# A change to a kernel

A Trainium2 kernel in raw Bass. Each change is traced through the code before it is run; then its result is given, and at the end why.

## The inputs

From the reference program:

~~~python
kernel_name = 'mk_flamingo_gated_d2_seqx_r8_f6c735'
~~~

The reference program's inputs, by name, type and shape:

~~~text
x: float32 [32, 64, 256]
ctx_512: float32 [32, 64, 64]
g_xattn: float32 [2]
g_ffn: float32 [2]
L0_xattn_q_norm_w: float32 [256]
L0_xattn_k_norm_w: float32 [64]
L0_xattn_w_out: float32 [256, 256]
L0_ffn_router_scale: float32 [256]
L0_ffn_gate_w: float32 [256, 8]
L0_ffn_gate_up: float32 [8, 256, 512]
L0_ffn_down: float32 [8, 256, 256]
L0_ffn_per_expert_scale: float32 [8]
L1_xattn_Wq: float32 [2048, 256]
L1_xattn_w_kc_q: float32 [16, 128, 192]
L1_xattn_w_kc_kv: float32 [16, 128, 64]
L1_xattn_W_qr: float32 [16, 192, 64]
L1_xattn_W_kr: float32 [16, 64, 64]
L1_xattn_Wo: float32 [256, 2048]
L1_ffn_gate_w: float32 [256, 768]
L1_ffn_up_w: float32 [256, 768]
L1_ffn_down_w: float32 [768, 256]
L1_ffn_gate_scale: float32 [768]
L1_ffn_up_scale: float32 [768]
L1_ffn_down_scale: float32 [256]
~~~

## The kernel

This version passes the check below. Parts that the changes do not touch are left out, as marked.

~~~python
import concourse.bass as bass
from concourse import mybir
from contextlib import ExitStack
FP32 = mybir.dt.float32
F32R = mybir.dt.float32r
BF16 = mybir.dt.bfloat16
I32 = mybir.dt.int32
U32 = mybir.dt.uint32
ALU = mybir.AluOpType
ACT = mybir.ActivationFunctionType
AX = mybir.AxisListType
B, S, C, DCTX = 32, 64, 256, 64
P = 128
NT = B * S // P
NBLK, TPB = NT // 4, 4
BT = TPB * P
CT = C // P
H, HD, KVH = 16, 16, 4
NE, ED = 8, 256
KD, DCQ, R = 128, 192, 64
# ... lines 21 to 30 left out
class Link:
    def __init__(self, eng, sem, base=0):
        self.eng, self.sem, self.base, self.n = eng, sem, base, 0
    def __call__(self, ins):
        ins.then_inc(self.sem, 1)
        self.n += 1
        self.eng.wait_ge(self.sem, self.base + self.n)
def rsqrt(nc, link, y, v, tmp):
    link(nc.vector.tensor_scalar(tmp.bitcast(I32), v.bitcast(I32), 1, None, ALU.logical_shift_right))
    estimate = 0x5F3759DF - (3 << 23) - (1 << 31)
    link(nc.vector.tensor_scalar(y.bitcast(I32), tmp.bitcast(I32), -1.0, float(estimate), ALU.mult, ALU.add))
    for i in range(3):
        link(nc.vector.scalar_tensor_tensor(tmp, v, 4.0 ** (3 - i), y, ALU.mult, ALU.mult))
        link(nc.vector.tensor_tensor(tmp, tmp, y, ALU.mult))
        link(nc.vector.scalar_tensor_tensor(y, tmp, -3.0, y, ALU.add, ALU.mult))
def split_passes(hi, lo):
    return ((hi[0], hi[1]), (lo[0], hi[1]), (hi[0], lo[1]))
def ln_rstd(nc, g, link, second_eps=None):
    bn, mean, var, d = g["bn"], g["mean"][:], g["var"][:], g["ta"][:, 0]
    link(nc.vector.tensor_tensor(d, bn[:, :, 1], bn[:, :, 4], ALU.subtract))
    link(nc.vector.tensor_tensor(var, bn[:, :, 2], bn[:, :, 5], ALU.add))
    nc.vector.tensor_tensor(mean, bn[:, :, 1], bn[:, :, 4], ALU.add)
# ... lines 53 to 55 left out
    link(nc.vector.scalar_tensor_tensor(var, d, 0.25, var, ALU.mult, ALU.add))
    v = g["ta"]
    if second_eps is None:
        link(nc.vector.tensor_scalar(v[:, 0], var, LN_EPS, None, ALU.add))
        rsqrt(nc, link, g["r"][:, 0], v[:, 0], g["tb"][:, 0])
    else:
        nc.vector.tensor_scalar(v[:, 0], var, LN_EPS, None, ALU.add)
        link(nc.vector.tensor_scalar(v[:, 1], var, 1.0 + second_eps, LN_EPS * second_eps, ALU.mult, ALU.add))
        rsqrt(nc, link, g["r"][:], v[:], g["tb"][:])
        link(nc.vector.tensor_tensor(v[:, 0], v[:, 0], g["r"][:, 0], ALU.mult))
        link(nc.vector.tensor_tensor(g["r2"][:], v[:, 0], g["r"][:, 1], ALU.mult))
def stack_kernel(nc, a, out):
    top = ExitStack()
    def scope(stack, phase=""):
        def sb(name, shape, dt=FP32):
            return stack.enter_context(nc.sbuf_tensor(phase + name, shape, dt))
        def pb(name, shape, dt=FP32):
            return stack.enter_context(nc.psum_tensor(phase + name, shape, dt))
        def sem(name):
            return stack.enter_context(nc.semaphore(phase + name))
        return sb, pb, sem
    with top:
        sb, _, _ = scope(top)
        g = {
            "x": sb("x_res", [P, NT, C]),
            "const": sb("const", [P, C_MASK]),
            "kvr": sb("kv_roped_dup", [P, B, DCTX]),
            "mhi": sb("m_hi", [P, CT, H * DCTX], F32R),
# ... lines 84 to 91 stand in the diff
            "dsg": sb("ffn_down_scale", [P, C]),
            "bn": sb("bn_stats", [P, NT, 6]),
            "mean": sb("mean", [P, NT]),
            "var": sb("variance", [P, NT]),
            "r": sb("rstd", [P, 2, NT]),
            "r2": sb("second_rstd", [P, NT]),
            "ta": sb("small_a", [P, 2, NT]),
            "tb": sb("small_b", [P, 2, NT]),
        }
        with ExitStack() as es:
            sbm, _, _ = scope(es)
            g["whi"] = sbm("moe_hi", [P, NE, 1536], F32R)
            g["wlo"] = sbm("moe_lo", [P, NE, 1536], F32R)
            with ExitStack() as es0:
# ... lines 106 to 108 left out
                g["kr"] = sb0("k_roped", [P, NT, DCTX])
# ... lines 110 to 124 left out
def setup_phase(nc, a, g, sb, pb, sem):
    ident = g["const"][:, C_ID:C_ID + P]
    ctx = sb("ctx_tok", [P, NT, DCTX])
    kn = sb("k_normed", [P, NT, DCTX])
    rk = sb("k_rstd", [P, NT])
    ms = sb("k_mean_sq", [P, NT])
    tmp = sb("newton", [P, NT])
    kt1 = sb("k_cos", [P, NT, DCTX])
    kt2 = sb("k_sin", [P, NT, DCTX])
# ... lines 134 to 140 left out
    gw = sb("router_w", [P, CT, NE])
    rsc = sb("router_scale", [P, CT])
    mask = sb("mask", [P, 512])
    ps_w = pb("ps_woutT", [P, 512])
# ... lines 145 to 148 left out
    with nc.Block() as block:
# ... lines 150 to 158 left out
        def _(act):
# ... lines 160 to 170 left out
            act.dma_start(gw[:], a["L0_ffn_gate_w"].rearrange("(t p) e -> p t e", p=P)).then_inc(s_small, 16)
# ... lines 172 to 180 left out
            act.activation(g["woutT"][:], ps_w[:], ACT.Copy)
# ... lines 182 to 184 left out
        def _(pe):
            pe.wait_ge(s_const, 16)
            pe.wait_ge(s_wo, 4 * 16)
            for g2 in range(2):
                for ot in range(2):
                    last = nc.tensor.transpose(ps_w[:, (2 * g2 + ot) * P:(2 * g2 + ot + 1) * P],
                                               wout[:, ot, g2 * P:(g2 + 1) * P], ident)
            last.then_inc(s_wt, 1)
        @block.vector
        def _(dve):
            link = Link(dve, s_v)
            dve.wait_ge(s_ctx, 16)
            link(nc.vector.tensor_tensor(kn[:], ctx[:], ctx[:], ALU.mult))
            link(nc.vector.tensor_reduce(ms[:], kn[:], AX.X, ALU.add))
            link(nc.vector.tensor_scalar(ms[:], ms[:], 1.0 / DCTX, RMS_EPS, ALU.mult, ALU.add))
# ... lines 200 to 203 left out
            for w, nh, cw, sw in ((qw, H, g["cqw"], g["sqw"]), (kw, KVH, ckw, skw)):
# ... lines 205 to 209 left out
            nc.vector.tensor_tensor(kt1[:], kn[:], bc(ckw[:], 1, NT), ALU.mult)
            k4, s4 = (v.rearrange("p t (h d) -> p t h d", d=HD) for v in (kn[:], kt2[:]))
            w4 = bc(skw[:].rearrange("p (h d) -> p h d", d=HD), 1, NT)
            nc.vector.tensor_tensor(s4[:, :, :, 0:8], k4[:, :, :, 8:16], w4[:, :, :, 0:8], ALU.mult)
            link(nc.vector.tensor_tensor(s4[:, :, :, 8:16], k4[:, :, :, 0:8], w4[:, :, :, 8:16], ALU.mult))
            link(nc.vector.tensor_tensor(g["kr"][:], kt1[:], kt2[:], ALU.add))
            nc.vector.tensor_copy(g["identb"][:], ident)
# ... lines 217 to 222 left out
            dve.wait_ge(s_small, 8 * 16)
            link(last)
            for t in range(CT):
                nc.vector.tensor_scalar(gw[:, t], gw[:, t], rsc[:, t:t + 1], float(C) ** -0.5,
# ... lines 227 to 234 stand in the diff
            ln_rstd(nc, g, link, RMS_EPS)
        @block.gpsimd
        def _(pool):
            link = Link(pool, s_g)
# ... lines 239 to 242 left out
            link(nc.gpsimd.tensor_tensor(g["kvr"][:, :, 0:32], g["ctxdup"][:, :, 32:64], bc(sin1[:, 0:32], 1, B), ALU.mult))
            link(nc.gpsimd.tensor_tensor(g["kvr"][:, :, 32:64], g["ctxdup"][:, :, 0:32], bc(sin1[:, 32:64], 1, B), ALU.mult))
            link(nc.gpsimd.tensor_tensor(g["kvr"][:], kv1[:], g["kvr"][:], ALU.add))
def attn0_phase(nc, a, g, sb, pb, sem):
    ident = g["const"][:, C_ID:C_ID + P]
    VW = HD + 1
    HH = H // 2
# ... lines 250 to 255 left out
    kbd = sb("k_blockdiag", [P, 4, 4, S])
    pr_ = sb("probs", [P, H, S])
    pT = sb("probsT", [P, H // 2, P])
    vbd = sb("v_blockdiag", [P, 2, KVH, 2 * VW])
    on = sb("heads_out", [P, H, HD])
    oT = sb("heads_outT", [P, 2, P])
    mx = sb("score_max", [P, H])
    rec = sb("sum_recip", [P, H])
    stage = sb("moe_stage", [P, 1536])
    ps_s = pb("ps_scores", [P, 2, 512])
    ps_pT = pb("ps_probsT", [P, H // 2, P])
    ps_qk = pb("ps_qkT", [P, 4, P])
    ps_o = pb("ps_heads", [P, 512])
    ps_oT = pb("ps_headsT", [P, 512])
    ps_y = pb("ps_y", [P, 512])
    pso = ps_o[:, 0:H * VW]
# ... lines 272 to 278 left out
    with nc.Block() as block:
        @block.sync
        def _(sp):
# ... lines 282 to 289 left out
            with sp.Fori(1, NE) as e:
# ... lines 291 to 293 left out
        def _(pool):
# ... lines 295 to 300 left out
            def repeat_k(t, first=False):
                if not first:
# ... lines 303 to 305 left out
            def values(t, first=False):
                if not first:
                    pool.wait_ge(s_pv, t)
                dst = vbd[:].rearrange("p b g (h w) -> p (b g) h w", w=VW)[:, :, :, 0:HD]
                src = g["ctxdup"][:, bass.ds(2 * t, 2), :].rearrange("p b (g d) -> p (b g) d", d=HD)
                nc.gpsimd.tensor_tensor(dst, bc(src, 2, 2), bc(bc(half, 1, 2 * KVH), 3, HD), ALU.mult).then_inc(s_vb, 1)
            def expert(e):
                pool.wait_ge(s_whi, e + 1)
                nc.gpsimd.tensor_tensor(g["wlo"][:, e, :], stage[:], g["whi"][:, e, :].bitcast(FP32),
                                        ALU.subtract).then_inc(s_wlo, 1)
            ones = vbd[:].rearrange("p b g (h w) -> p (b g) h w", w=VW)[:, :, :, HD]
            nc.gpsimd.tensor_copy(ones, bc(half, 1, 2 * KVH)).then_inc(s_v0, 1)
            repeat_k(0, first=True)
# ... lines 319 to 321 left out
            def step(t, first=False):
                repeat_k(t + 2)
                rotate(t + 2)
                values(t, first)
            step(0, first=True)
# ... lines 327 to 336 left out
        def _(dve):
            def rope_norm(t):
                nc.vector.tensor_scalar(qn[:], g["x"][:, t, :], g["mean"][:, bass.ds(t, 1)], g["r"][:, 1, bass.ds(t, 1)],
                                        ALU.subtract, ALU.mult).then_inc(s_qn, 1)
                dve.wait_ge(s_qn, t + 1)
                nc.vector.tensor_tensor(qc[:], qn[:], g["cqw"][:], ALU.mult).then_inc(s_qc, 1)
            def rope_sum(t, first=False):
                dve.wait_ge(s_qc, t + 1)
                dve.wait_ge(s_rot, 2 * (t + 1))
                if not first:
                    dve.wait_ge(s_qkT, t)
                nc.vector.tensor_tensor(qr[:], qc[:], qs[:], ALU.add).then_inc(s_qr, 1)
            def shift(t, j):
# ... lines 350 to 353 left out
                hs = slice(HH * j, HH * (j + 1))
                sv = ps_s[:, j].rearrange("p (h k) -> p h k", k=S)
                nc.vector.tensor_reduce(mx[:, hs], sv, AX.X, ALU.max).then_inc(s_mx, 1)
                dve.wait_ge(s_mx, n)
                nc.vector.tensor_tensor(pr_[:, hs], sv, bc(mx[:, hs], 2, S), ALU.subtract).then_inc(s_sh, 1)
# ... lines 359 to 364 left out
            def residual(t):
                dve.wait_ge(s_y, t + 1)
                nc.vector.scalar_tensor_tensor(g["x"][:, t, :], ps_y[:, 0:C], g["tg"][:, 0:1], g["x"][:, t, :],
                                               ALU.mult, ALU.add).then_inc(s_x, 1)
# ... lines 369 to 395 left out
        def _(act):
# ... lines 397 to 408 left out
            def probsT(t):
                act.wait_ge(s_pT, t + 1)
                nc.scalar.activation(pT[:], ps_pT[:], ACT.Copy).then_inc(s_pTe, 1)
            def headsT(t):
                act.wait_ge(s_oT, t + 1)
                nc.scalar.activation(oT[:], ps_oT[:, 0:2 * P], ACT.Copy).then_inc(s_oTe, 1)
            def expert(e):
                act.wait_ge(s_wl, 32 * (e + 1))
                nc.scalar.activation(g["whi"][:, e, :], stage[:], ACT.Copy).then_inc(s_whi, 1)
# ... lines 418 to 430 left out
            step(0, first=True)
# ... lines 432 to 439 left out
            step(15, scores=False, keys=False)
            headsT(15)
        @block.tensor
        def _(pe):
            def qkT(t):
# ... lines 445 to 447 left out
                for c in range(2):
                    nc.tensor.transpose(ps_qk[:, c], qr[:, c * P:(c + 1) * P], ident)
                for c in range(2):
                    last = nc.tensor.transpose(ps_qk[:, 2 + c], kr[:, c * P:(c + 1) * P], ident)
                last.then_inc(s_qkT, 1)
            def scores(t):
                pe.wait_ge(s_qkE, t + 1)
                for g2 in range(2):
                    nc.tensor.matmul(ps_s[:, g2], g["identb"][:], g["maskb"][:], start=True, stop=False,
                                     skip_group_check=True)
                    for b2 in range(2):
                        for ct in range(2):
                            o = ct * 256
                            last = nc.tensor.matmul(ps_s[64 * b2:64 * b2 + 64, g2, o:o + 256],
                                                    qT[64 * g2:64 * g2 + 64, ct, 64 * b2:64 * b2 + 64],
                                                    kbd[64 * g2:64 * g2 + 64, 2 * ct + b2],
                                                    start=False, stop=True, skip_group_check=True)
                    last.then_inc(s_sc, 1)
            def probsT(t):
                pe.wait_ge(s_pr, 2 * t + 2)
                for q in range(H // 2):
                    last = nc.tensor.transpose(ps_pT[:, q], pr_[:, 2 * q:2 * q + 2].rearrange("p h k -> p (h k)"), ident)
                last.then_inc(s_pT, 1)
            def heads(t):
                pe.wait_ge(s_pTe, t + 1)
                pe.wait_ge(s_vb, t + 1)
                for b2 in range(2):
                    for q in range(H // 2):
                        kvh = 2 * ((q // 2) % 2) + q // 4
                        last = nc.tensor.matmul(pso[64 * b2:64 * b2 + 64, q * 2 * VW:(q + 1) * 2 * VW],
                                                pT[:, q, 64 * b2:64 * b2 + 64], vbd[:, b2, kvh],
                                                start=True, stop=True)
                last.then_inc(s_pv, 1)
            def headsT(t):
                pe.wait_ge(s_on, t + 1)
                ov = on[:].rearrange("p (c h) d -> p c (h d)", c=2)
                for c in range(2):
                    last = nc.tensor.transpose(ps_oT[:, c * P:(c + 1) * P], ov[:, c], ident)
# ... lines 486 to 491 left out
            def step(t, first=False, next_scores=True, keys=True):
                probsT(t)
                if not first:
                    headsT(t - 1)
                if next_scores:
                    scores(t + 1)
                if not first:
# ... lines 499 to 504 left out
            scores(0)
            qkT(1)
            step(0, first=True)
            with pe.Fori(1, NT - 2) as t:
                step(t)
            step(NT - 2, keys=False)
            step(NT - 1, next_scores=False, keys=False)
            headsT(NT - 1)
            project(NT - 1)
def moe_phase(nc, a, g, sb, pb, sem):
    ident = g["const"][:, C_ID:C_ID + P]
    y = sb("y", [P, TPB, C])
    yhi = sb("yT_hi", [P, CT, BT], F32R)
    ylo = sb("yT_lo", [P, CT, BT], F32R)
    gl = sb("gelu", [P, 2, BT])
    ac = sb("act", [P, 2, BT])
    ahi = sb("act_hi", [P, 2, 2, BT], F32R)
    alo = sb("act_lo", [P, 2, 2, BT], F32R)
    lg = sb("logits", [P, TPB, NE])
    pb_ = sb("router_probs", [P, TPB, NE])
# ... lines 525 to 530 left out
    c0 = sb("comb0", [P, TPB, NE])
    c1 = sb("comb1", [P, TPB, NE])
    comb = sb("comb", [P, TPB, NE])
# ... lines 534 to 545 left out
    ps_g = [pb(f"ps_gate{f}", [P, BT]) for f in range(2)]
    ps_u = [pb(f"ps_up{f}", [P, BT]) for f in range(2)]
    ps_t = pb("ps_yT", [P, CT, BT])
    ps_d = pb("ps_down", [P, TPB, C])
    s_v = sem("dve_step")
    s_yn, s_yt, s_yh, s_yl = sem("y_normed"), sem("y_transposed"), sem("y_hi"), sem("y_lo")
    s_lg, s_rx, s_re = sem("logits_ready"), sem("router_shifted"), sem("router_exp")
    s_gu, s_gl, s_ac, s_ah, s_al = sem("gate_up_ready"), sem("gelu_ready"), sem("act_ready"), sem("act_hi"), sem("act_lo")
# ... lines 554 to 560 stand in the diff
        @block.sync
        def _(sp):
            def load(gr):
                hs = bass.ds(GH * gr, GH)
                hk = bass.ds(KD * GH * gr, KD * GH)
                sp.dma_start(wkcq[:], a["L1_xattn_w_kc_q"][hs].rearrange("h k q -> k h q")).then_inc(s_wl, 16)
                for t in range(2):
                    src = a["L1_xattn_W_qr"][hs, 96 * t:96 * t + 96, :].rearrange("h q r -> q h r")
                    sp.dma_start(wqr[:, t], src).then_inc(s_wl, 16)
                sp.dma_start(wkr[:], a["L1_xattn_W_kr"][hs].rearrange("h d r -> d h r")).then_inc(s_wl, 16)
                src = a["L1_xattn_Wq"].rearrange("(h k) c -> k h c", k=KD)[:, hs, :]
                sp.dma_start(wq[:], src).then_inc(s_wl, 16)
                sp.dma_start(wkv[:], a["L1_xattn_w_kc_kv"][hs].rearrange("h k d -> k h d")).then_inc(s_wl, 16)
                src = a["L1_xattn_Wo"].rearrange("(t o) n -> o t n", o=P)[:, :, hk]
                sp.dma_start(wo[:], src).then_inc(s_wl, 16)
# ... lines 576 to 580 left out
        def _(dve):
            def normed(k):
                for u in range(TPB):
                    t = TPB * k + u
                    nc.vector.tensor_scalar(y[:, u], g["x"][:, t, :], g["mean"][:, bass.ds(t, 1)], g["r"][:, 0, bass.ds(t, 1)],
                                            ALU.subtract, ALU.mult).then_inc(s_yn, 1)
            def low(k):
                dve.wait_ge(s_yh, k + 1)
                nc.vector.tensor_tensor(ylo[:], ps_t[:], yhi[:].bitcast(FP32), ALU.subtract).then_inc(s_yl, 1)
            def shift(k):
# ... lines 591 to 601 stand in the diff
                link(nc.vector.tensor_tensor(pb_[:], pb_[:], bc(m4[:], 2, NE), ALU.mult))
                dve.sem_inc(s_pw, 1)
                for u in range(TPB):
                    last = nc.vector.max(top8[:, u], pb_[:, u])
                link(last)
                link(nc.vector.tensor_tensor(s4[:], top8[:, :, 0], top8[:, :, 1], ALU.add))
# ... lines 608 to 613 left out
                link(nc.vector.reciprocal(m4[:], s4[:]))
                link(nc.vector.tensor_tensor(tw[:], top8[:, :, 0:2], bc(m4[:], 2, 2), ALU.mult))
                iota = bc(g["const"][:, C_IOTA:C_IOTA + NE], 1, TPB)
                for c, j in ((c0, 0), (c1, 1)):
# ... lines 618 to 624 stand in the diff
            def mix(k, e):
                for u in range(TPB):
                    t = TPB * k + u
                    if u % 2 == 0:
                        dve.wait_ge(s_dn, 2 * NE * k + (2 * e + u // 2 + 1))
                    if e:
                        dve.wait_ge(s_mix, TPB * NE * k + (TPB * (e - 1) + u + 1))
                    nc.vector.scalar_tensor_tensor(g["x"][:, t, :], ps_d[:, u], comb[:, u, e:e + 1], g["x"][:, t, :],
                                                   ALU.mult, ALU.add).then_inc(s_mix, 1)
            def statistics(k):
                for u in range(TPB):
                    t = TPB * k + u
                    dve.wait_ge(s_mix, TPB * NE * k + (TPB * (NE - 1) + u + 1))
                    nc.vector.bn_stats(g["bn"][:, t, :], g["x"][:, t, :])
            def products(k, e):
                n = MT * k + (e + 1)
                if e == 0:
                    dve.wait_ge(s_mt, n)
                    nc.vector.tensor_copy(kcqT, ps_t[0:96].rearrange("p t (h k) -> p t h k", h=GH)).then_inc(s_me, 1)
                elif e == 1:
                    dve.wait_ge(s_mt, n)
                    nc.vector.tensor_copy(a1T[:], ps_t[:, 0, 0:2 * KD].rearrange("p (h k) -> p h k", h=2)).then_inc(s_me, 1)
                elif e == 3:
                    dve.wait_ge(s_mt, n)
                    nc.vector.tensor_copy(a2[:], ps_t[:, :, 0:2 * DCTX].rearrange("p h (q d) -> p h q d", q=2)).then_inc(s_me, 1)
                elif e == 4:
                    dve.wait_ge(s_me, ME * k + 6)
                    nc.vector.tensor_tensor(g["mlo"][:, :, bass.ds(k * 256, 256)], ps_t[:, 0].rearrange("p (t n) -> p t n", t=CT),
                                            g["mhi"][:, :, bass.ds(k * 256, 256)].bitcast(FP32),
                                            ALU.subtract).then_inc(s_me, 1)
            def act_(k, e, f):
                m = 2 * NE * k + (2 * e + f + 1)
                if not isinstance(m, int):
                    m = dve.snap(m)
                dve.wait_ge(s_gl, m)
                nc.vector.tensor_tensor(ac[:, f], gl[:, f], ps_u[f][:], ALU.mult).then_inc(s_ac, 1)
                dve.wait_ge(s_ah, m)
                nc.vector.tensor_tensor(alo[:, e % 2, f], ac[:, f], ahi[:, e % 2, f].bitcast(FP32),
                                        ALU.subtract).then_inc(s_al, 1)
            def block_(k, last=False):
                for e in range(NE - 1):
                    act_(k, e + 1, 0)
                    act_(k, e + 1, 1)
                    if e == NE - 2 and not last:
# ... lines 669 to 673 left out
                if last:
                    mix(k, NE - 1)
                else:
                    shift(k + 1)
                    act_(k + 1, 0, 0)
                    router(k + 1)
                    act_(k + 1, 0, 1)
                    mix(k, NE - 1)
                statistics(k)
                if not last:
                    weights(k + 1)
# ... lines 685 to 694 stand in the diff
            block_(NBLK - 1, last=True)
        @block.scalar
        def _(act):
            def high(k):
                act.wait_ge(s_yt, k + 1)
                nc.scalar.activation(yhi[:], ps_t[:], ACT.Copy).then_inc(s_yh, 1)
            def router(k):
                act.wait_ge(s_rx, k + 1)
                nc.scalar.activation(pb_[:], lg[:], ACT.Exp).then_inc(s_re, 1)
            def products(k, e):
                n = MT * k + (e + 1)
                if e == 1:
                    act.wait_ge(s_mt, n)
                    nc.scalar.activation(krT[:], ps_t[:, 1, 0:2 * DCTX], ACT.Copy).then_inc(s_me, 1)
                elif e == 2:
                    act.wait_ge(s_mt, n)
                    nc.scalar.activation(woT, ps_t[:].rearrange("p t (h c) -> p (t h) c", h=2), ACT.Copy).then_inc(s_me, 1)
                elif e == 4:
                    act.wait_ge(s_mt, n)
                    nc.scalar.activation(g["pm"][:, bass.ds(k * 2, 2), :], ps_t[:, 1].rearrange("p (t n) -> p t n", t=2), ACT.Copy)
                    nc.scalar.activation(g["mhi"][:, :, bass.ds(k * 256, 256)], ps_t[:, 0].rearrange("p (t n) -> p t n", t=CT),
                                         ACT.Copy).then_inc(s_me, 1)
            def act_(k, e):
                for f in range(2):
                    m = 2 * NE * k + (2 * e + f + 1)
                    if not isinstance(m, int):
                        m = act.snap(m)
                    act.wait_ge(s_gu, m)
                    nc.scalar.activation(gl[:, f], ps_g[f][:], ACT.Gelu).then_inc(s_gl, 1)
                    act.wait_ge(s_ac, m)
                    nc.scalar.activation(ahi[:, e % 2, f], ac[:, f], ACT.Copy).then_inc(s_ah, 1)
            def block_(k, last=False):
                for e in range(NE - 1):
                    act_(k, e + 1)
                    products(k, e)
                if not last:
                    high(k + 1)
# ... lines 732 to 739 stand in the diff
        @block.tensor
        def _(pe):
            whi, wlo = g["whi"], g["wlo"]
            def yT(k):
                for u in range(TPB):
                    pe.wait_ge(s_yn, TPB * k + (u + 1))
                    for c in range(CT):
                        last = nc.tensor.transpose(ps_t[:, c, u * P:(u + 1) * P], y[:, u, c * P:(c + 1) * P], ident)
                last.then_inc(s_yt, 1)
# ... lines 749 to 759 stand in the diff
                    if not first:
                        pe.wait_ge(s_ac, 2 * NE * k + 2 * (e - 1) + (f + 1))
                    for ps, o in ((ps_g[f], f * P), (ps_u[f], ED + f * P)):
                        for j, (w, yy) in enumerate(split_passes((whi, yhi), (wlo, ylo))):
                            for c in range(CT):
                                last = nc.tensor.matmul(ps[:], w[:, e, c * 512 + o:c * 512 + o + P], yy[:, c],
                                                        start=(j + c == 0), stop=(j == 2 and c == 1))
                    last.then_inc(s_gu, 1)
            def down(k, e, first=False):
                pe.wait_ge(s_al, 2 * NE * k + 2 * (e + 1))
                for u in range(TPB):
                    if not first and u % 2 == 0:
                        pe.wait_ge(s_mix, TPB * NE * k + TPB * (e - 1) + (u + 2))
                    for j, (w, aa) in enumerate(split_passes((whi, ahi), (wlo, alo))):
# ... lines 774 to 776 left out
                                                    start=(j + f == 0), stop=(j == 2 and f == 1))
                    if u % 2:
                        last.then_inc(s_dn, 1)
            def products(k, e):
                heads = [(h, h // 2, h % 2) for h in range(GH)]
                if e == 0:
                    pe.wait_ge(s_wl, 16 * LOADS * (k + 1))
                    for t in range(2):
                        for h in range(GH):
                            last = nc.tensor.transpose(ps_t[0:96, t, h * KD:(h + 1) * KD],
                                                       wkcq[:, h, 96 * t:96 * t + 96], ident)
                elif e == 1:
                    pe.wait_ge(s_me, ME * k + 1)
                    for h, pr, h2 in heads:
                        for t in range(2):
                            nc.tensor.matmul(ps_t[64 * h2:64 * h2 + 64, 0, pr * KD:(pr + 1) * KD],
                                                    wqr[:, t, h], kcqT[:, t, h], start=(t == 0), stop=(t == 1))
                    for pr in range(2):
                        last = nc.tensor.transpose(ps_t[:, 1, pr * DCTX:(pr + 1) * DCTX],
                                                   wkr[:, 2 * pr:2 * pr + 2, :].rearrange("p h r -> p (h r)"),
                                                   ident[0:DCTX, 0:DCTX])
                elif e == 2:
                    pe.wait_ge(s_me, ME * k + 3)
                    for h in range(GH):
                        for ot in range(2):
                            o = (h % 2) * C + ot * P
                            last = nc.tensor.transpose(ps_t[:, h // 2, o:o + P], wo[:, ot, h * KD:(h + 1) * KD], ident)
                elif e == 3:
                    pe.wait_ge(s_me, ME * k + 4)
                    for h, pr, h2 in sorted(heads, key=lambda v: v[2]):
                        last = nc.tensor.matmul(ps_t[:, h2, pr * DCTX:(pr + 1) * DCTX], a1T[64 * h2:64 * h2 + 64, pr],
                                                krT[64 * h2:64 * h2 + 64, pr], start=True, stop=True)
                elif e == 4:
                    pe.wait_ge(s_me, ME * k + 5)
                    for h, pr, h2 in heads:
                        nc.tensor.matmul(ps_t[64 * h2:64 * h2 + 64, 1, pr * C:(pr + 1) * C], wkv[:, h], woT[:, h],
                                         start=True, stop=True)
                    for ct in range(CT):
                        for h, pr, h2 in heads:
                            o = (ct * GH + h) * DCTX
                            last = nc.tensor.matmul(ps_t[:, 0, o:o + DCTX], wq[:, h, ct * P:(ct + 1) * P], a2[:, h2, pr],
# ... lines 818 to 821 left out
            def block_(k, first=False, last=False):
                for e in range(NE):
                    if e + 1 < NE:
                        up(k, e + 1)
                        products(k, e)
                    elif not last:
                        logits(k + 1)
                        up(k + 1, 0)
                    if e == NE - 2 and not last:
                        pe.wait_ge(s_me, ME * (k + 1))
# ... lines 832 to 839 stand in the diff
            block_(NBLK - 1, last=True)
def attn1_phase(nc, a, g, sb, pb, sem):
    ident = g["const"][:, C_ID:C_ID + P]
    NP = H // 2
    HH = H // 2
# ... lines 845 to 853 stand in the diff
    mx = sb("score_max", [P, H])
    sm = sb("prob_sum", [P, H])
    rec = sb("sum_recip", [P, H])
    raw = sb("ffn_raw", [P, 3 * 1536])
    QN = 3 * 1536 // NBLK
    p2 = sb("power_of_two", [P, QN])
    rnd = sb("rounded", [P, QN])
    ps_s = pb("ps_scores", [P, 2, 512])
# ... lines 862 to 872 stand in the diff
                                   sem("ctx_in_sbuf"), sem("y_ready"))
    s_x, s_yf = sem("x_updated"), sem("y_bank_free")
    QSTEPS = 6
    with nc.Block() as block:
        @block.sync
        def _(sp):
            for j, (name, t) in enumerate((("L1_ffn_gate_w", 2), ("L1_ffn_up_w", 2), ("L1_ffn_down_w", 6))):
# ... lines 880 to 882 left out
        def _(pool):
            half = g["const"][:, C_HALF:C_HALF + 2]
            def keys(t, u, first=False):
                if not first:
                    pool.wait_ge(s_c, t - (TPB - 1))
# ... lines 888 to 893 stand in the diff
                for u in range(TPB):
                    keys(TPB * k + u, u)
        @block.vector
        def _(dve):
            def const_or_snap(n):
                return n if isinstance(n, int) else dve.snap(n)
            def normed(k):
                for u in range(TPB):
                    t = TPB * k + u
                    nc.vector.tensor_scalar(y[:, u], g["x"][:, t, :], g["mean"][:, bass.ds(t, 1)], g["r"][:, 0, bass.ds(t, 1)],
                                            ALU.subtract, ALU.mult).then_inc(s_yn, 1)
            def low(k):
                dve.wait_ge(s_yh, k + 1)
                nc.vector.tensor_tensor(ylo[:], ps_c[:], yhi[:].bitcast(FP32), ALU.subtract).then_inc(s_yl, 1)
            def ffn_weights(k):
                link = Link(dve, s_q8, k * QSTEPS)
# ... lines 910 to 912 left out
                link(nc.vector.tensor_tensor(rnd[:], w, p2[:], ALU.add))
                link(nc.vector.tensor_tensor(rnd[:], rnd[:], p2[:], ALU.subtract))
                link(nc.vector.tensor_scalar(p2[:], rnd[:], OVERFLOW, 0.0, ALU.mult, ALU.mult))
                link(nc.vector.tensor_tensor(g["wq8"][:, bass.ds(k * QN, QN)], rnd[:], p2[:], ALU.add))
                assert link.n == QSTEPS
            def shift(t, j):
                n = const_or_snap(2 * t + (j + 1))
                hs = slice(HH * j, HH * (j + 1))
                sv = ps_s[:, j].rearrange("p (h k) -> p h k", k=S)
# ... lines 922 to 924 left out
                nc.vector.tensor_tensor(z[:, hs], sv, bc(mx[:, hs], 2, S), ALU.subtract).then_inc(s_sh, 1)
            def normalise(t, j):
                n = const_or_snap(2 * t + (j + 1))
                hs = slice(HH * j, HH * (j + 1))
                dve.wait_ge(s_ex, n)
                nc.vector.tensor_reduce(sm[:, hs], z[:, hs], AX.X, ALU.add).then_inc(s_sum, 1)
# ... lines 931 to 933 left out
                nc.vector.tensor_tensor(z[:, hs], z[:, hs], bc(rec[:, hs], 2, S), ALU.mult).then_inc(s_pr, 1)
            def residual(t):
                n = const_or_snap(t + 1)
                dve.wait_ge(s_y, n)
                nc.vector.scalar_tensor_tensor(g["x"][:, t, :], ps_y[:, 0:C], g["tg"][:, 1:2], g["x"][:, t, :],
                                               ALU.mult, ALU.add).then_inc(s_x, 1)
# ... lines 940 to 951 left out
                            normalise(t + 1, j)
                    residual(t)
                    if u == 1 and not last:
                        normed(k + 1)
# ... lines 956 to 961 stand in the diff
            for j in range(2):
                shift(0, j)
                normalise(0, j)
            with dve.Fori(0, NBLK - 1) as k:
# ... lines 966 to 968 left out
        def _(act):
            def high(k):
                act.wait_ge(s_yt, k + 1)
                nc.scalar.activation(yhi[:], ps_c[:], ACT.Copy).then_inc(s_yh, 1)
# ... lines 973 to 982 stand in the diff
            def exps(t, j):
                act.wait_ge(s_sh, 2 * t + (j + 1))
                hs = slice(HH * j, HH * (j + 1))
                nc.scalar.activation(z[:, hs], z[:, hs], ACT.Exp).then_inc(s_ex, 1)
            def ctxT(t):
                act.wait_ge(s_c, t + 1)
                nc.scalar.activation(cT[:].rearrange("p q b s -> p b q s"), ps_c[:].rearrange("p b (q s) -> p b q s", q=NP),
                                     ACT.Copy).then_inc(s_ce, 1)
            def block_(k, last=False):
                for u in range(TPB):
# ... lines 993 to 995 left out
                    if u == 2 and not last:
                        high(k + 1)
                    if u == 3 and not last:
                        queries(k + 1)
# ... lines 1000 to 1015 stand in the diff
        @block.tensor
        def _(pe):
            def yT(k):
                for u in range(TPB):
                    pe.wait_ge(s_yn, TPB * k + (u + 1))
                    for c in range(CT):
                        last = nc.tensor.transpose(ps_c[:, c, u * P:(u + 1) * P], y[:, u, c * P:(c + 1) * P], ident)
                last.then_inc(s_yt, 1)
            def queries(k):
                for p in range(NP):
                    if p >= 2:
                        pe.wait_ge(s_qe, NP * k + (p - 1))
                    for j, (w, yy) in enumerate(split_passes((g["mhi"], yhi), (g["mlo"], ylo))):
                        for c in range(CT):
# ... lines 1030 to 1046 stand in the diff
                for p in range(NP):
                    last = nc.tensor.transpose(ps_pT[:, p], z[:, 2 * p:2 * p + 2].rearrange("p h k -> p (h k)"), ident)
                last.then_inc(s_pT, 1)
            def ctxT(t, u):
                pe.wait_ge(s_pTe, t + 1)
                for b2 in range(2):
                    last = nc.tensor.matmul(ps_c[:, b2], kvbd[u][:, b2], pT[:, :, 64 * b2:64 * b2 + 64],
                                            start=True, stop=True)
                last.then_inc(s_c, 1)
            def project(t):
                pe.wait_ge(s_ce, t + 1)
                pe.wait_ge(s_yf, t + 1)
                for p in range(NP):
                    last = nc.tensor.matmul(ps_y[:, 0:C], cT[:, p].rearrange("p b s -> p (b s)"), g["pm"][:, p],
                                            start=(p == 0), stop=(p == NP - 1))
                last.then_inc(s_y, 1)
            def block_(k, last=False):
                for u in range(TPB):
                    t = TPB * k + u
                    more = not (last and u == TPB - 1)
                    un = (u + 1) % TPB
                    probsT(t)
                    if u == 2 and not last:
                        yT(k + 1)
                    if u == 3 and not last:
# ... lines 1072 to 1096 stand in the diff
def ffn_phase(nc, a, g, out, sb, pb, sem):
    ident = g["const"][:, C_ID:C_ID + P]
    wg, wu, wd = (g["wq8"][:, j * 1536:(j + 1) * 1536] for j in range(3))
    y = sb("y", [P, TPB, C])
    yhi = sb("yT_hi", [P, CT, BT], F32R)
    ylo = sb("yT_lo", [P, CT, BT], F32R)
    sg = sb("silu", [P, 2, BT])
    ac = sb("act", [P, 2, BT])
    ahi = sb("act_hi", [P, FT, BT], F32R)
    alo = sb("act_lo", [P, FT, BT], F32R)
    ot = sb("scaled", [P, TPB, C])
    ps_g = [pb(f"ps_gate{f}", [P, BT]) for f in range(2)]
    ps_u = [pb(f"ps_up{f}", [P, BT]) for f in range(2)]
    ps_t = pb("ps_yT", [P, CT, BT])
    ps_d = pb("ps_down", [P, TPB, C])
    s_v = sem("dve_step")
    s_yn, s_yt, s_yh, s_yl = sem("y_normed"), sem("y_transposed"), sem("y_hi"), sem("y_lo")
    s_gu, s_sg, s_ac, s_ah, s_al = sem("gate_up_ready"), sem("silu_ready"), sem("act_ready"), sem("act_hi"), sem("act_lo")
    s_dn, s_sc, s_x, s_out = sem("down_ready"), sem("scaled"), sem("x_final"), sem("stored")
    with nc.Block() as block:
        @block.sync
        def _(sp):
            ov = out.rearrange("(t b) s c -> t (b s) c", b=2)
            with sp.Fori(0, NT) as t:
                sp.wait_ge(s_x, t + 1)
                sp.dma_start(ov[bass.ds(t, 1)].rearrange("t p c -> (t p) c"), g["x"][:, t, :]).then_inc(s_out, 16)
            sp.wait_ge(s_out, 16 * NT)
        @block.vector
        def _(dve):
            def normed(k):
                for u in range(TPB):
                    t = TPB * k + u
                    nc.vector.tensor_scalar(y[:, u], g["x"][:, t, :], g["mean"][:, bass.ds(t, 1)], g["r"][:, 0, bass.ds(t, 1)],
                                            ALU.subtract, ALU.mult).then_inc(s_yn, 1)
            def low(k):
                dve.wait_ge(s_yh, k + 1)
                nc.vector.tensor_tensor(ylo[:], ps_t[:], yhi[:].bitcast(FP32), ALU.subtract).then_inc(s_yl, 1)
            def block_(k, last=False):
                for f in range(FT):
# ... lines 1136 to 1140 left out
                    nc.vector.tensor_tensor(alo[:, f], ac[:, f % 2], ahi[:, f].bitcast(FP32), ALU.subtract).then_inc(s_al, 1)
# ... lines 1142 to 1150 left out
                for u in range(TPB):
                    t = TPB * k + u
                    dve.wait_ge(s_sc, TPB * k + (u + 1))
                    nc.vector.tensor_tensor(g["x"][:, t, :], g["x"][:, t, :], ot[:, u], ALU.add).then_inc(s_x, 1)
            ln_rstd(nc, g, Link(dve, s_v))
# ... lines 1156 to 1161 left out
        def _(act):
            def high(k):
                act.wait_ge(s_yt, k + 1)
                nc.scalar.activation(yhi[:], ps_t[:], ACT.Copy).then_inc(s_yh, 1)
            def block_(k, last=False):
                for f in range(FT):
# ... lines 1168 to 1171 left out
                    nc.scalar.activation(ahi[:, f], ac[:, f % 2], ACT.Copy).then_inc(s_ah, 1)
# ... lines 1173 to 1179 left out
        def _(pe):
            def yT(k):
                for u in range(TPB):
                    pe.wait_ge(s_yn, TPB * k + (u + 1))
                    for c in range(CT):
                        last = nc.tensor.transpose(ps_t[:, c, u * P:(u + 1) * P], y[:, u, c * P:(c + 1) * P], ident)
                last.then_inc(s_yt, 1)
            def block_(k, last=False):
                for f in range(FT):
                    if f >= 2:
                        pe.wait_ge(s_ac, FT * k + (f - 1))
                    if f == 0:
                        pe.wait_ge(s_yl, k + 1)
                    for ps, w in ((ps_g[f % 2], wg), (ps_u[f % 2], wu)):
                        for j, yy in enumerate((yhi, ylo)):
                            for c in range(CT):
                                last_ = nc.tensor.matmul(ps[:], w[:, c * FI + f * P:c * FI + (f + 1) * P], yy[:, c],
# ... lines 1197 to 1201 left out
                for u in range(TPB):
                    for f in range(FT):
                        for j, aa in enumerate((ahi, alo)):
# ... lines 1205 to 1252 left out
~~~

## The check

Each version is built for the chip and then run in the instruction-level simulator with its race detector on. The run must end, and the outputs must be finite and agree with the reference within bounds. A version can fail by a data race, a semaphore race, a deadlock, NaN or inf, wrong values, a read of memory that it has not written, or a refusal by the build. The simulator fills memory that was never written with NaN and refuses most reads of bytes that still belong to an earlier tile.

## Change 1, to the kernel above

~~~diff
--- before.py
+++ after.py
@@ -84,8 +84,7 @@
             "mlo": sb("m_lo", [P, CT, H * DCTX], F32R),
             "pm": sb("p_out", [P, H // 2, C]),
             "tg": sb("tanh_gates", [P, 4]),
-            "gwhi": sb("router_hi", [P, CT, NE], F32R),
-            "gwlo": sb("router_lo", [P, CT, NE], F32R),
+            "gws": sb("router_hi_lo", [P, CT, 2, NE], F32R),
             "pes": sb("expert_scale", [P, NE]),
             "fgs": sb("ffn_gate_scale", [P, FT]),
             "fus": sb("ffn_up_scale", [P, FT]),
@@ -227,8 +226,9 @@
                                         ALU.mult, ALU.mult).then_inc(s_v, 1)
             link.n += CT
             dve.wait_ge(s_v, link.n)
-            link(nc.vector.tensor_copy(g["gwhi"][:], gw[:]))
-            nc.vector.tensor_tensor(g["gwlo"][:], gw[:], g["gwhi"][:].bitcast(FP32), ALU.subtract)
+            hi, lo = g["gws"][:, :, 0], g["gws"][:, :, 1]
+            link(nc.vector.tensor_copy(hi, gw[:]))
+            nc.vector.tensor_tensor(lo, gw[:], hi.bitcast(FP32), ALU.subtract)
             dve.wait_ge(s_tg, 1)
             nc.vector.tensor_scalar(g["pes"][:], g["pes"][:], g["tg"][:, 2:3], None, ALU.mult)
             nc.vector.tensor_scalar(g["dsg"][:], g["dsg"][:], g["tg"][:, 3:4], None, ALU.mult)
@@ -554,7 +554,7 @@
     s_dn, s_mix = sem("down_ready"), sem("mixed")
     s_rt, s_pw, s_wl = sem("router_step"), sem("router_wait"), sem("weights_loaded")
     s_mt, s_me = sem("products_ready"), sem("products_read")
-    STEPS = 18
+    STEPS = 20
     LOADS = 7
     MT, ME = 5, 7
     with nc.Block() as block:
@@ -591,11 +591,14 @@
                 link = Link(dve, s_rt, k * STEPS)
                 r2 = bc(g["r2"][:, bass.ds(TPB * k, TPB)], 2, NE)
                 dve.wait_ge(s_lg, k + 1)
-                link(nc.vector.tensor_tensor(lg[:], ps_t[:, 0, 0:TPB * NE].rearrange("p (u e) -> p u e", e=NE), r2, ALU.mult))
+                lv = ps_t[:, 0, 0:TPB * 2 * NE].rearrange("p (u j e) -> p j u e", j=2, e=NE)
+                link(nc.vector.tensor_tensor(c1[:], lv[:, 0], r2, ALU.mult))
+                link(nc.vector.tensor_tensor(lg[:], lv[:, 1], r2, ALU.mult))
+                link(nc.vector.tensor_tensor(lg[:], lg[:], c1[:], ALU.add))
                 link(nc.vector.tensor_reduce(m4[:], lg[:], AX.X, ALU.max))
                 nc.vector.tensor_tensor(lg[:], lg[:], bc(m4[:], 2, NE), ALU.subtract).then_inc(s_rx, 1)
             def router(k):
-                link = Link(dve, s_rt, k * STEPS + 2)
+                link = Link(dve, s_rt, k * STEPS + 4)
                 dve.wait_ge(s_re, k + 1)
                 link(nc.vector.tensor_reduce(s4[:], pb_[:], AX.X, ALU.add))
                 link(nc.vector.reciprocal(m4[:], s4[:]))
@@ -618,7 +621,7 @@
                     link(nc.vector.tensor_tensor(c[:], iota, bc(ixf[:, :, j], 2, NE), ALU.is_equal))
                     link(nc.vector.tensor_tensor(c[:], c[:], bc(tw[:, :, j], 2, NE), ALU.mult))
                 link(nc.vector.tensor_tensor(c0[:], c0[:], c1[:], ALU.add))
-                assert link.n == STEPS - 3, link.n
+                assert link.n == STEPS - 5, link.n
             def weights(k):
                 nc.vector.tensor_tensor(comb[:], c0[:], bc(g["pes"][:], 1, TPB), ALU.mult).then_inc(s_rt, 1)
                 dve.wait_ge(s_rt, STEPS * (k + 1))
@@ -685,10 +688,10 @@
             ln_rstd(nc, g, Link(dve, s_v), ROUTER_EPS)
             normed(0)
             low(0)
+            act_(0, 0, 0)
+            act_(0, 0, 1)
             shift(0)
-            act_(0, 0, 0)
             router(0)
-            act_(0, 0, 1)
             weights(0)
             with dve.Fori(0, NBLK - 1) as k:
                 block_(k)
@@ -732,8 +735,8 @@
                     router(k + 1)
                     act_(k + 1, 0)
             high(0)
+            act_(0, 0)
             router(0)
-            act_(0, 0)
             with act.Fori(0, NBLK - 1) as k:
                 block_(k)
             block_(NBLK - 1, last=True)
@@ -749,11 +752,11 @@
             def logits(k):
                 pe.wait_ge(s_yl, k + 1)
                 for u in range(TPB):
-                    parts = [(yy, ww) for yy in (yhi, ylo) for ww in (g["gwhi"], g["gwlo"])]
-                    for j, (yy, ww) in enumerate(parts):
+                    for j, yy in enumerate((yhi, ylo)):
                         for c in range(CT):
-                            last = nc.tensor.matmul(ps_t[:, 0, u * NE:(u + 1) * NE], yy[:, c, u * P:(u + 1) * P], ww[:, c],
-                                                    start=(j + c == 0), stop=(j == 3 and c == 1))
+                            last = nc.tensor.matmul(ps_t[:, 0, u * 2 * NE:(u + 1) * 2 * NE], yy[:, c, u * P:(u + 1) * P],
+                                                    g["gws"][:, c].rearrange("p j e -> p (j e)"),
+                                                    start=(j + c == 0), stop=(j + c == 2))
                 last.then_inc(s_lg, 1)
             def up(k, e, first=False):
                 for f in range(2):
@@ -832,8 +835,8 @@
                         yT(k + 1)
                     down(k, e, first and e == 0)
             yT(0)
+            up(0, 0, first=True)
             logits(0)
-            up(0, 0, first=True)
             block_(0, first=True)
             with pe.Fori(1, NBLK - 1) as k:
                 block_(k)
@@ -845,9 +848,9 @@
     y = sb("y", [P, TPB, C])
     yhi = sb("yT_hi", [P, CT, BT], F32R)
     ylo = sb("yT_lo", [P, CT, BT], F32R)
-    qt = sb("q_tilT", [P, NP, BT])
+    qt = sb("q_tilT_blockdiag", [P, H, TPB, 2, S])
     kvbd = [sb(f"kv_blockdiag{u}", [P, 2, P]) for u in range(TPB)]
-    kvbT = sb("kv_blockdiagT", [P, 2, P])
+    kvT = sb("kvT", [P, NT, S])
     z = sb("probs", [P, H, S])
     pT = sb("probsT", [P, NP, P])
     cT = sb("ctxT", [P, NP, 2, S])
@@ -862,11 +865,10 @@
     ps_pT = pb("ps_probsT", [P, NP, P])
     ps_c = pb("ps_ctxT", [P, 2, 512])
     ps_y = pb("ps_y", [P, 512])
-    ps_k = pb("ps_kvT", [P, 512])
     s_v, s_raw, s_q8 = sem("dve_step"), sem("raw_loaded"), sem("fp8_step")
     s_yn, s_yt, s_yh, s_yl = sem("y_normed"), sem("y_transposed"), sem("y_hi"), sem("y_lo")
     s_q, s_qe = sem("q_ready"), sem("q_in_sbuf")
-    s_kb, s_kT, s_kTe = sem("kv_ready"), sem("kv_transposed"), sem("kvT_in_sbuf")
+    s_kb, s_kT, s_kTe, s_q0 = sem("kv_ready"), sem("kv_transposed"), sem("kvT_in_sbuf"), sem("q_zeroed")
     s_sc, s_mx, s_sh, s_ex, s_sum, s_rec, s_pr = (sem("scores_ready"), sem("max_ready"), sem("scores_shifted"),
                                                   sem("exp_ready"), sem("sum_ready"), sem("recip_ready"), sem("probs_ready"))
     s_pT, s_pTe, s_c, s_ce, s_y = (sem("probs_transposed"), sem("probsT_in_sbuf"), sem("ctx_ready"),
@@ -888,6 +890,7 @@
                 src = g["kvr"][:, bass.ds(2 * t, 2), :]
                 nc.gpsimd.tensor_tensor(kvbd[u][:].rearrange("p b (h d) -> p b h d", h=2), bc(src, 2, 2),
                                         bc(bc(half, 1, 2), 3, DCTX), ALU.mult).then_inc(s_kb, 1)
+            nc.gpsimd.memset(qt[:, HH:H], 0.0).then_inc(s_q0, 1)
             for u in range(TPB):
                 keys(u, u, first=True)
             with pool.Fori(1, NBLK) as k:
@@ -956,6 +959,7 @@
             dve.sem_inc(s_yf, 1)
             ln_rstd(nc, g, Link(dve, s_v))
             normed(0)
+            nc.vector.memset(qt[:, 0:HH], 0.0).then_inc(s_q0, 1)
             low(0)
             dve.wait_ge(s_raw, 48)
             ffn_weights(0)
@@ -973,10 +977,11 @@
             def queries(k):
                 for p in range(NP):
                     act.wait_ge(s_q, NP * k + (p + 1))
-                    nc.scalar.activation(qt[:, p], ps_c[:, p % 2], ACT.Copy).then_inc(s_qe, 1)
-            def kvT(t):
-                act.wait_ge(s_kT, t + 1)
-                nc.scalar.activation(kvbT[:], ps_k[:, 0:2 * P], ACT.Copy).then_inc(s_kTe, 1)
+                    for h2 in range(2):
+                        for b in range(2):
+                            src = ps_c[64 * h2:64 * h2 + 64, p % 2].rearrange("p (u b s) -> p u b s", u=TPB, b=2)[:, :, b]
+                            last = nc.scalar.activation(qt[64 * b:64 * b + 64, 2 * p + h2, :, b], src, ACT.Copy)
+                    last.then_inc(s_qe, 1)
             def probsT(t):
                 act.wait_ge(s_pT, t + 1)
                 nc.scalar.activation(pT[:], ps_pT[:], ACT.Copy).then_inc(s_pTe, 1)
@@ -1000,16 +1005,15 @@
                     if more:
                         exps(t + 1, 0)
                     ctxT(t)
-                    if not (last and u >= 2):
-                        kvT(t + 2)
                     if more:
                         exps(t + 1, 1)
+            act.wait_ge(s_kT, 1)
+            nc.scalar.activation(kvT[:].rearrange("p (q t) s -> p q (t s)", q=NP), ps_pT[:], ACT.Copy).then_inc(s_kTe, 1)
             high(0)
+            act.wait_ge(s_q0, 2)
             queries(0)
-            kvT(0)
             exps(0, 0)
             exps(0, 1)
-            kvT(1)
             with act.Fori(0, NBLK - 1) as k:
                 block_(k)
             block_(NBLK - 1, last=True)
@@ -1030,17 +1034,11 @@
                             last = nc.tensor.matmul(ps_c[:, p % 2], w[:, c, p * P:(p + 1) * P], yy[:, c],
                                                     start=(j + c == 0), stop=(j == 2 and c == 1))
                     last.then_inc(s_q, 1)
-            def kvT(t, u):
-                pe.wait_ge(s_kb, t + 1)
-                for b2 in range(2):
-                    last = nc.tensor.transpose(ps_k[:, b2 * P:(b2 + 1) * P], kvbd[u][:, b2], ident)
-                last.then_inc(s_kT, 1)
-            def scores(u, j):
-                for p in range(4 * j, 4 * j + 4):
-                    for b2 in range(2):
-                        c = u * P + 64 * b2
-                        last = nc.tensor.matmul(ps_s[64 * b2:64 * b2 + 64, j, (p % 4) * P:(p % 4 + 1) * P],
-                                                qt[:, p, c:c + 64], kvbT[:, b2], start=True, stop=True)
+            def scores(t, u, j):
+                for h in range(HH * j, HH * (j + 1)):
+                    last = nc.tensor.matmul(ps_s[:, j, (h % HH) * S:(h % HH + 1) * S],
+                                            qt[:, h, u].rearrange("p b s -> p (b s)"), kvT[:, t],
+                                            start=True, stop=True)
                 last.then_inc(s_sc, 1)
             def probsT(t):
                 pe.wait_ge(s_pr, 2 * t + 2)
@@ -1072,25 +1070,24 @@
                         queries(k + 1)
                         pe.wait_ge(s_qe, NP * (k + 2))
                     if more:
-                        pe.wait_ge(s_kTe, t + 2)
-                        scores(un, 0)
+                        scores(t + 1, un, 0)
                     if u == 2 and not last:
                         pe.wait_ge(s_yl, k + 2)
                     ctxT(t, u)
                     if more:
-                        scores(un, 1)
-                    if not (last and u >= 2):
-                        kvT(t + 2, (u + 2) % TPB)
+                        scores(t + 1, un, 1)
                     project(t)
+            for t in range(NT):
+                last = nc.tensor.transpose(ps_pT[:, t // 2, (t % 2) * S:(t % 2 + 1) * S],
+                                           g["kvr"][0:S, 2 * t:2 * t + 2].rearrange("p b d -> p (b d)"), ident[0:S, 0:S])
+            last.then_inc(s_kT, 1)
             yT(0)
             pe.wait_ge(s_yl, 1)
             queries(0)
-            kvT(0, 0)
             pe.wait_ge(s_kTe, 1)
             pe.wait_ge(s_qe, NP)
-            scores(0, 0)
-            scores(0, 1)
-            kvT(1, 1)
+            scores(0, 0, 0)
+            scores(0, 0, 1)
             with pe.Fori(0, NBLK - 1) as k:
                 block_(k)
             block_(NBLK - 1, last=True)
~~~

### Trace

1. The hunks, in order.
- `gwhi`/`gwlo` become one SBUF tile `gws` [P, CT, 2, NE] F32R.
- Setup writes `hi`/`lo` as strided views of `gws`.
- MoE: `STEPS` goes from 18 to 20.
- `shift` reads `ps_t[:, 0, 0:64]` in two instructions, uses `c1` as scratch and makes 4 links. `router` base is +4, and its assert becomes `STEPS - 5`.
- DVE, ACT and PE prologues reorder: `act_(0, 0, ...)` goes before `shift(0)`/`router(0)`, and `up(0, 0, first=True)` before `logits(0)`.
- `logits` does 4 matmuls per `u` with 16 moving columns.
- attn1: `qt` becomes [P, H, TPB, 2, S] block diagonal, `kvT` [P, NT, S] replaces `kvbT`, `ps_k` goes, and `s_q0` is new.
- attn1: memsets of `qt` on Pool and DVE; `queries` on ACT writes four blocks per `p`.
- attn1: the per-step `kvT` functions on ACT and PE are removed; one set of transposes through `ps_pT` replaces them; `scores` loses its per-`t` wait.

2. `gws`. `link(nc.vector.tensor_copy(hi, gw[:]))` fills [:, :, 0] and is waited on; `lo` then fills [:, :, 1]. All 2 x 2 x 8 elements per partition are written. The only printed reader outside setup, `logits`, uses the new name and stands in a later phase. Closed.

3. Step counts. `shift` links mult, mult, add, reduce: 4. `router` starts at k*20 + 4 and must link 20 - 5 = 15 times, the same as the old 18 - 3 = 15, and its links are untouched. `weights` adds 1: 4 + 15 + 1 = 20, and `dve.wait_ge(s_rt, STEPS * (k + 1))` is met. Does `c1` as scratch clobber anything? Its last reader is `link(... c0[:], c0[:], c1[:], ALU.add)` in the earlier `router`, waited on before the next `shift`. Closed.

4. `logits` layout. Output columns are u*16 .. u*16+15, with hi products at j=0 and lo at j=1; four `u` end at column 64. `lv` has (u j e) in that order, and lv[:, 0] + lv[:, 1] gives the sum. Flags: j + c is 0 only at (0,0) and 2 only at (1,1), so there is one start and one stop. Each `u` finishes its group before the next start clears the bank's bits; the Trainium skill's PSUM page says a start clears bits, not data, so earlier columns stay. Closed.

5. MoE prologue on PE. The new order is `yT(0)`, `up(0, 0, first=True)`, `logits(0)`, `block_(0, first=True)`. Does `up` wait for its moving operands? Its body is printed in full between the hunk and the context: `for f in range(2):`, then `if not first: pe.wait_ge(s_ac, ...)`, then matmuls over `split_passes((whi, yhi), (wlo, ylo))` reading `yy[:, c]`. With `first=True` it waits for nothing.

The writers are ACT's `nc.scalar.activation(yhi[:], ps_t[:], ACT.Copy).then_inc(s_yh, 1)` after `act.wait_ge(s_yt, k + 1)`, and DVE's `ylo` subtract, which increments `s_yl`. The PE wait for them is `pe.wait_ge(s_yl, k + 1)`, the first line of `logits`. It used to stand before `up(0, 0)`; now it comes after it.

By hand: `yT(0)` waits `s_yn` 1..4, issues 8 transposes, and the last raises `s_yt` to 1. PE's next instruction is the matmul f=0, j=0, c=0 with `whi[:, 0, ...]` and `yhi[:, 0]`. At that moment ACT can only just be released by `s_yt`, `s_yh` is 0 and `s_yl` is 0. The `j == 1` pass reuses `yhi`; the `j == 2` pass reads `ylo`, which needs ACT and then DVE. No semaphore orders either write before these reads. This is the failure: PE reads of `yhi`/`ylo` against unordered ACT and DVE writes, on every schedule.

6. Later trips. In `block_`, `logits(k + 1)` still precedes `up(k + 1, 0)`, so its `s_yl` wait covers the loop. Only the prologue is uncovered.

7. The same reorder on `ps_t`. `products(0, 0)` transposes into `ps_t[0:96, t, ...]`, over the logits that `shift(0)` reads. Formerly `up(0, 1)` waiting on `s_ac` >= 1 came after `shift(0)`; now `act_(0, 0, 0)` and `act_(0, 0, 1)` raise `s_ac` to 2 before `shift(0)`. The remaining guard is `pe.wait_ge(s_wl, ...)`; what gates the first load is in left-out lines 576 to 580, so this one stays open.

8. Does the new order deadlock? DVE `act_(0, 0, 0)` needs `s_gl`, which needs `s_gu` from `up(0, 0)`, which waits for nothing. ACT `router(0)` needs `s_rx` from `shift(0)`, which follows both `act_` calls; those need `s_ah` from ACT's `act_(0, 0)`, now earlier too. No cycle.

9. attn1 `qt`. `act.wait_ge(s_q0, 2)` needs both the Pool and DVE memsets, each one increment, before `queries(0)`. ACT writes qt[64b.., 2p+h2, :, b], sources and destinations both [64, 4, 64], starting at partition 0 or 64. Off-diagonal blocks keep zeros. `scores` takes a 128 x 128 stationary and 64 moving columns, and eight heads fill 512 columns, one bank. Closed.

10. attn1 `kvT`. The transposes read 64 partitions by 128 columns with a 64 x 64 identity and write 128 x 64 into `ps_pT`; 16 of them fill 8 x 128 columns. ACT copies after `s_kT` >= 1, PE waits `s_kTe` >= 1 before `scores(0, 0, 0)`, and `probsT(0)` comes later still. Closed.

11. Waits that went with the removed PE `kvT`: `pe.wait_ge(s_kb, t + 1)`. Who now orders Pool's `kvbd[u]` writes before `ctxT`, which reads `kvbd[u][:, b2]`? `ctxT` waits only `pe.wait_ge(s_pTe, t + 1)`, an ACT count, and no printed PE line waits on `s_kb` any more. ACT's `s_q0` wait covers Pool's memset, which comes before the `keys` calls. So Pool's write and PE's read of `kvbd` are unordered, for t = 0 and for every reuse. A second race, in a later phase.

12. PSUM in attn1: 2 + 2 + 2 + 1 = 7 banks printed. The SBUF total cannot be formed from the printed lines.

13. Weighing. Step 5 is met first and is certain: `up(0, 0, first=True)` reads `yhi` and `ylo` with no wait. Step 11 is a like fault later; step 7 is only possible. The stale bytes could instead surface as an unwritten read or as wrong values, but the fault is two engines touching the same SBUF bytes with no order, which the race detector is expected to report.

Verdict before the run: it fails with a data race (chance of passing: 3 in 100).

### Result

The version read memory that it had not written, or went out of bounds.

~~~text
RuntimeError: Attempt to read data for sbuf tensor moe_yT_hi (id: 67) accessed memory that's potentially conflicting with
  - k_roped (line 71, 
~~~

## Trying a fix

Step 5: `moe_yT_hi` is `yhi`, read by `up(0, 0, first=True)` before any write, so some of its bytes still belong to `k_roped`, whose line is the cut 71. A wait for `s_yl` must precede it. Step 11's `s_kb` wait and step 7's `shift(0)` order need mending too.

~~~diff
--- before.py
+++ after.py
@@ -689,7 +689,7 @@
             normed(0)
             low(0)
+            shift(0)
             act_(0, 0, 0)
             act_(0, 0, 1)
-            shift(0)
             router(0)
             weights(0)
@@ -836,4 +836,5 @@
                     down(k, e, first and e == 0)
             yT(0)
+            pe.wait_ge(s_yl, 1)
             up(0, 0, first=True)
             logits(0)
@@ -1047,4 +1048,5 @@
                 last.then_inc(s_pT, 1)
             def ctxT(t, u):
+                pe.wait_ge(s_kb, t + 1)
                 pe.wait_ge(s_pTe, t + 1)
                 for b2 in range(2):
~~~

`s_yl` at 1 follows both `yhi` and `ylo` writes. `shift(0)` before `act_` makes `s_ac` cover its `ps_t` reads again; both `act_` calls stay before `router(0)`, as ACT's order needs, so no cycle arises. `s_kb` at t + 1 covers each `kvbd` write. No tile or count grows. Left-out lines and the new block-diagonal `qt` writes remain the risk, which looks small. Chance of passing: 85 in 100.

The patched version passed the check.

The run confirms that the three edits together pass, not each alone, and not on a chip. The new `s_yl` wait cures the stale read; the other two edits restore order whose absence no run tested. Moving `shift(0)` gives up part of the change's DVE reorder: both `act_` calls now come after the logits are ready. A PE wait on `s_rt` in `products` at `e == 0`, for the count that covers both of `shift`'s reads of `ps_t`, could keep it.

## Why change 1 failed

The deciding rule, that most reads of bytes that still belong to an earlier tile are refused, comes from the check. In the kernel before the change, `pe.wait_ge(s_yl, k + 1)` inside `logits(0)` ran before `up(0, 0, first=True)`; the DVE step behind `s_yl` itself waits on `s_yh`.

A chip could be harmed: by the Trainium skill's architecture page engines synchronise only through semaphores, so nothing would keep PE from multiplying stale bytes (not run).

The trace in hindsight. Step 5 found the right read and the missing wait. Step 13 chose the wrong class: it wrote "the race detector is expected to report", assuming without a check that the race report comes before the memory check. It even named an unwritten read as the alternative. The code argued for that alternative: this is the first use of `yhi` in the phase, its only writer so far is ACT's copy, and PE needs no further event after `yT(0)`. `g["kr"]` is allocated in an inner scope, and the check refuses most reads of bytes still owned by an earlier tile. A race between a read and a first write can therefore stop at the read itself. On a later trip, with `yhi` already written, that refusal would not apply.

Step 11's second fault, `kvbd` read in `ctxT` with no PE wait on `s_kb`, is absent from the patched version, which adds `pe.wait_ge(s_kb, t + 1)`. The failing run stopped before it, so that fault alone was not run. Step 7 left the `ps_t` reorder open. The patched version puts `shift(0)` before `act_(0, 0, 0)` again: the `s_ac` count that PE awaits in `up(0, 1)`, ahead of `products(0, 0)`, then follows both of `shift`'s reads of `ps_t`. Whether the reorder alone would have failed was not run either.

To carry over. When a prologue is reordered, check that the call moved forward does not lose a wait held inside the call it overtook. If the exposed read is the tile's first use in reused SBUF, weigh a stale-tile refusal above a race report in this checker.
